# A change to a kernel

A Trainium2 kernel in raw Bass. Each change is traced through the code before it is run; then its result is given, and at the end why.

## The inputs

The reference program's inputs, by name, type and shape:

~~~text
L0_attn_x: float32 [8, 512, 256]
L0_attn_wq: float32 [64, 256]
L0_attn_wk: float32 [64, 256]
L0_attn_wv: float32 [64, 256]
L0_attn_wo: float32 [256, 64]
L0_ffn_gate_w: float32 [8, 256]
L0_ffn_wg: float32 [8, 256, 352]
L0_ffn_wu: float32 [8, 256, 352]
L0_ffn_wd: float32 [8, 352, 256]
L0_ffn_swg: float32 [256, 704]
L0_ffn_swu: float32 [256, 704]
L0_ffn_swd: float32 [704, 256]
L1_attn_Wq: float32 [256, 256]
L1_attn_bq: float32 [256]
L1_attn_Wk: float32 [256, 256]
L1_attn_bk: float32 [256]
L1_attn_Wv: float32 [256, 256]
L1_attn_bv: float32 [256]
L1_attn_Wp: float32 [256, 256]
L1_attn_bp: float32 [256]
L1_ffn_W1: float32 [8, 256, 1024]
L1_ffn_W2: float32 [8, 1024, 256]
L1_ffn_Wg: float32 [256, 8]
L1_ffn_bg: float32 [8]
~~~

## The kernel

This version passes the check below. Parts that the changes do not touch are left out, as marked.

~~~python
import itertools
from contextlib import ExitStack
import concourse.bass as bass
from concourse import mybir
F32 = mybir.dt.float32
F32R = mybir.dt.float32r
BF16 = mybir.dt.bfloat16
I32 = mybir.dt.int32
ALU = mybir.AluOpType
ACT = mybir.ActivationFunctionType
AX = mybir.AxisListType
P = 128
B, N, E = 8, 512, 256
TPB = N // P
NT = B * TPB
EC = E // P
D0 = 64
NX = 8
TOP = (2, 1)
INTER = 352
SI = 704
HID = 1024
NBLK = (NT * TOP[0] + NX - 1, NT * TOP[1] + NX - 1)
NBLK0, NBLK1 = NBLK
H, DH = 16, 16
G = 4
NG = H // G
ROWS_H = 3 * DH
ROWS_S, ROWS_T = 2 * ROWS_H, 2 * ROWS_H + 4
SLOTS = 4
EPS = 1e-5
MASKED = -3.0e38
DC = 3
IC = [P, P, INTER - 2 * P]
SC = [P] * 5 + [SI - 5 * P]
NC = len(SC)
HC = HID // P
CH = 4
BEGIN, LEAD, LAST_STAGE = (0, 1, 2, 4, 6, 8, 10, 12), 10, 10
BM = B - 2
MIX_STEPS = LEAD + NC * BM + 2
ROUTED_AT = BEGIN[-1] + LAST_STAGE + 1
NU = B * NG
PRE = 4 * NG
AGAIN_AT, VALUES_AT = 6, 10
FIRST_STEP = -PRE - 10
TURN_AT = (-11, 43)
EARLY_B = 5
EARLY = (EARLY_B * N - NX * (P - 1)) // P
GATE_AT = [PRE * b + (46 if b in (EARLY_B - 1, B - 1) else 50) for b in range(B)]
PICK_AT = [range(at + 2, at + 4) for at in GATE_AT]
RANKS_AT = [at + 4 for at in GATE_AT]
PLACES_AT = [range(at + 5, at + 7) if b == EARLY_B - 1 else range(at + 5, at + 8) for b, at in enumerate(GATE_AT)]
for b in (B - 2, B - 1):
    PICK_AT[b], RANKS_AT[b], PLACES_AT[b] = [GATE_AT[b] + 1], GATE_AT[b] + 2, [GATE_AT[b] + 3]
LIST_AT = [range(PLACES_AT[EARLY_B - 1][-1] + 1, PLACES_AT[EARLY_B - 1][-1] + 4), PLACES_AT[-1]]
LISTED_AT = [at[-1] for at in LIST_AT]
ROWS_AT = [130, 131, 134, 137, 140, 143, 146, 150, 154, 159, 161, 163]
UP_AT = ROWS_AT[1:] + [165]
DOWN_AT = [135, 138, 141, 144, 147, 152, 156, 160, 162, 164, 166, 168]
LATE_AT = LISTED_AT[1] + 9
ROWS_AT += [LATE_AT - 1] + [LATE_AT + 2 * k for k in range(NBLK1 - EARLY - 1)]
UP_AT += [LATE_AT + 2 * k for k in range(NBLK1 - EARLY)]
DOWN_AT += [LATE_AT + 2 * k + 3 for k in range(NBLK1 - EARLY)]
PIECES_AT = [[LISTED_AT[0] + 1 + n for n in range(EARLY_B * TPB // CH)],
             [LISTED_AT[1] + 1 + n // 2 for n in range(NT // CH)]]
FETCH_AT = [PIECES_AT[0][-1] + 2 + k for k in range(3)] + [at - 4 for at in ROWS_AT[3:EARLY]]
FETCH_AT += [max(at - 4, PIECES_AT[1][-1] + 2) for at in ROWS_AT[EARLY:]]
LAST_STEP = DOWN_AT[-1] + 3
LATER_AT, LATER_END = (-24, -22, -20, -18, -10, -6, -5, -4, -3, -2, -1, 0), 1
def due(step, k):
    return [b for b in range(B) if BEGIN[b] + k == step]
def chunk(step, k):
    n = step - LEAD - k
    return [divmod(n, NC)] if 0 <= n < NC * BM else []
def unit(step, first, n):
    u, i = divmod(step - first, 4)
    return [(u, i)] if 0 <= u < NU and i < n else []
def batch(step, first, n=1):
    b, i = divmod(step - first, PRE)
    return [(b, i)] if 0 <= b < B and i < n else []
def spread(step, at):
    return [(b, n) for n, first in enumerate(at) for b, _ in batch(step, first)]
def qk_due(step):
    return spread(step, (-9, -7, -1, 1))
def v_due(step):
    return spread(step, (-8, -2, 0, 4))
def residual_due(step):
    return spread(step, (29, 35))
def blocks_at(step, at, behind=0):
    return [k for k in range(NBLK1) if at[k] + behind == step]
def piece(step, behind=0):
    return [(i, n) for i in range(2) for n, at in enumerate(PIECES_AT[i]) if at + behind == step]
def later(step, behind=0):
    at = (LATER_AT + (LATER_END,))[behind:]
    return [(BM + n // NC, n % NC) for n in range(len(LATER_AT)) if at[n] == step]
def window(i):
    return max(i - 1, 0) * P, min(i + 2, TPB) * P
def norm_numbers():
    number = {}
    for step in range(MIX_STEPS):
        for k, norm in ((7, 1), (0, 0)):
            for b in due(step, k):
                number[norm, b] = len(number)
    for step in range(FIRST_STEP, LAST_STEP):
        for first, norm in ((36, 3), (-15, 2)):
            for b, _ in batch(step, first):
                number[norm, b] = len(number)
    return number
NORM = norm_numbers()
def build(nc, a, out):
    ctx = ExitStack()
    with ctx:
        def sb(name, shape, dt=F32):
            return ctx.enter_context(nc.sbuf_tensor(name, shape, dt))
        def sem(name):
            return ctx.enter_context(nc.semaphore(name))
        X = sb("X", [P, NT, E])
        ARENA = 32768
        arena_at = nc.sbuf_base
        arena = sb("arena", [P, ARENA])
        def over(name, word, shape, dt):
            return nc.alloc_sbuf_tensor_at(name, shape, dt, offset=arena_at + 4 * word)
# ... lines 124 to 130 left out
        before = sb("before", [P, P])
# ... lines 132 to 159 left out
        normed = [nc.dram_tensor(f"normed{l}", [NT * P, E], F32, kind="Internal").ap() for l in range(2)]
        resid = nc.dram_tensor("resid", [NT * P, E], F32, kind="Internal").ap()
        results = nc.dram_tensor("results", [NBLK0 * P, E], F32, kind="Internal").ap()
        strips = nc.dram_tensor("strips", [2, 2, H // 2, 3, DH, N], F32, kind="Internal").ap()
        psum = ctx.enter_context(nc.psum_tensor("psum", [P, 8, 512], F32))
        def carve(t, at, *shape):
            n = 1
            for s in shape:
                n *= s
            v = t[:, at:at + n]
            names = "abcd"[:len(shape)]
            if len(shape) > 1:
                v = v.rearrange(f"p ({' '.join(names)}) -> p {' '.join(names)}",
                                **{k: s for k, s in zip(names, shape)})
            return v
# ... lines 175 to 198 left out
        PAD = 2 * NT * P
# ... lines 200 to 237 left out
        heads = lambda v: v.rearrange("p (h d) -> p h d", d=DH)
        scale = (3.0 / D0) ** 0.5
        ident_made, iota_made, rows_made, consts_made = (
            sem(n) for n in ("ident_made", "iota_made", "rows_made", "consts_made"))
# ... lines 242 to 269 left out
        (pads_zeroed, key_pads_made, pads_made, moe_added, bias_added, v_made, hi_made, lo_made, maxima_placed,
         mx_made, maxima_made, p_exped, p_masked, less_made, shift_made, oT_made, rec_made, o_made, oT2_made, proj_added) = (
            sem(n) for n in (
                "pads_zeroed", "key_pads_made", "pads_made", "moe_added", "bias_added", "v_made", "hi_made", "lo_made",
                "maxima_placed", "mx_made", "maxima_made", "p_exped", "p_masked", "less_made", "shift_made", "oT_made", "rec_made",
                "o_made", "oT2_made", "proj_added"))
        aTs_read, pieces_read, count_made, masks_zeroed, token_step = (
            sem(n) for n in ("aTs_read", "pieces_read", "count_made", "masks_zeroed", "token_step"))
        block = ctx.enter_context(nc.Block())
        done, bank_of, in_bank = {}, {}, {}
        fills = [0] * 8
        def emptied(kind, *k):
# ... lines 282 to 295 left out
            if kind == "out":
                b, h = k
                return a_added, 2 * b + h + 1
            if kind == "up":
                b, c, u = k
                return (sil_made, aTs_made)[u], b * NC + c + 1
            if kind == "y":
                return s_added, k[0] + 1
            if kind == "counts":
                return route_step, SLOTS_AT
            if kind == "invert":
                return tokens_made, 1
            if kind == "ranks":
                return counted, k[0] + 1
            if kind == "list":
                return tokens_listed, k[0] + 1
            if kind == "rows":
                l, b = k
                return xsT_made[l], b + 1
            if kind == "up0":
                b, u = k
                return (sil0_made, hsil_made)[u], b + 1
            if kind == "h0":
                return aT0_made, k[0] + 1
            if kind == "down0":
                return y_made[0], k[0] + 1
            if kind == "scores":
                u, i, hd = k
                return mx_made, (u * TPB + i) * G + hd + 1
            if kind == "again":
                u, j, hd = k
                return p_exped, (u * TPB + j) * 2 + hd // 2 + 1
            if kind == "maxima":
                return maxima_placed, G // 2 * (k[0] + 1)
            if kind == "values":
                return oT_made, k[0] + 1
            if kind == "o":
                return o_made, k[0] + 1
            if kind == "qk":
                return lo_made, qk_number(*k) + 1
            if kind == "v":
                b, t = k
                return v_made, TPB * b + t + 1
            if kind == "project":
                b, c = k
                return oT2_made, 2 * b + c + 1
            if kind == "residual":
                b, half = k
                return proj_added, 2 * b + half + 1
            if kind == "up1":
                return h_made, k[0] + 1
            if kind == "down1":
                return y_made[1], k[0] + 1
            raise KeyError(kind)
        def fill(e, key, bk):
            if bk in in_bank:
                e.wait_ge(*emptied(*in_bank[bk]))
            fills[bk] += 1
            in_bank[bk], bank_of[key], done[key] = key, bk, (bank_full[bk], fills[bk])
        turns = {}
        def next_of(ring):
            n = turns.get(ring, 0)
            turns[ring] = n + 1
            return ring[n % len(ring)]
        def qk_number(b, c, i):
            return 4 * b + 2 * c + i
        PLACED, KEPT = 3, 3
        H_RING = ((2, 3), (4, 5))
        def a_ring(s):
            return (6, 7) if s >= LEAD else (6, 7, 0, 1, 2, 3, 4, 5)
        LIST_BANK, LIST_UNITS = (2, 3), range((LISTED_AT[0] + 2) // 4, (PIECES_AT[0][-1] + 1) // 4 + 1)
        AGAIN = (3, 4)
        Y_BANKS, LATER_Y, LATER_RING = (0, 1), (2, 5), ((0, 1), (3, 4))
        def m_ring(s):
            return (5, 6, 7) if s > LATER_END else (6, 7)
        def pT(u, j):
            return pT_slots[(u * TPB + j) % 5]
        def s_ring(u):
            return (0, 1) if u in (0, *LIST_UNITS) else (0, 1, 2)
        def xn_slot(norm, b):
            return NORM[norm, b] % 2
        def norm_number(norm, b):
            return NORM[norm, b] - 2 * B
        def wait_stored(e, norm, b):
            n = NORM[norm, b]
            before_it = [k for k, m in NORM.items() if m < n and m % 2 == n % 2 and k[0] in (1, 3)]
            if before_it and before_it[-1][0] == 3:
                e.wait_ge(tokens_kept[before_it[-1][1]], 16 * 2)
            elif before_it:
                e.wait_ge(normed_kept[n % 2], 16 * len(before_it))
        HOT_AT, SLOTS_AT, SLOT_AT, EXPERT_AT = 17, 33, 39, 42
        COUNTS_STEP, PIECES_STEP = 5, 13
        ROUTE_AT, INVERT_AT = 2048, 0
        V_NAMES = ("lg", "sc", "eq", "cand", "hot0", "hot1", "tot", "incl")
        route_tiles = {n: carve(work, ROUTE_AT + 256 * i, NT, NX) for i, n in enumerate(V_NAMES)}
        hot_r = [carve(work, INVERT_AT + i * CH * P // 2, CH * P // 2).bitcast(BF16)
                 .rearrange("p (t r) -> p t r", t=CH) for i in range(4)]
        HOT_B = CH * 3 * NBLK0 // 2
        hot_b = [carve(work, INVERT_AT + 4 * CH * P // 2 + i * HOT_B, HOT_B).bitcast(BF16)
                 .rearrange("p (t k b) -> p t k b", t=CH, k=3) for i in range(4)]
        def pe_turn_batch(e, norm, b, ring, halves=range(EC)):
            s = xn_slot(norm, b)
            e.wait_ge(xn_made, NORM[norm, b] + 1)
            for c in halves:
                bk = next_of(ring)
                fill(e, ("turn", norm, b, c), bk)
                for t in range(TPB):
                    m = e.transpose(psum[:, bk, t * P:(t + 1) * P], xn[:, s, t, c * P:(c + 1) * P], ident[:, :])
                m.then_inc(bank_full[bk], 1)
        def pe_gate(e, l, b, src, norm, ring):
            e.wait_ge(xnT_act, NORM[norm, b] + 1)
            e.wait_ge(xnT_dve, NORM[norm, b] + 1)
            bk = next_of(ring)
            fill(e, ("gate", l, b), bk)
            for t in range(TPB):
                for c in range(EC):
                    m = e.matmul(psum[:, bk, t * NX:(t + 1) * NX], src[:, c, t * P:(t + 1) * P], w_gate[:, l, c, :],
                                 start=(c == 0), stop=(c == EC - 1))
            m.then_inc(bank_full[bk], 1)
# ... lines 415 to 433 left out
        def pe_energy(e, b, ring):
            bk = next_of(ring)
            fill(e, ("energy", b), bk)
            e.wait_ge(kv_made, b + 1)
            for t in range(TPB):
                m = e.matmul(psum[0:D0, bk, 0:D0], kv_sb[:, b % 2, t, D0:2 * D0], kv_sb[:, b % 2, t, 0:D0],
                             start=(t == 0), stop=(t == TPB - 1))
            m.then_inc(bank_full[bk], 1)
        def pe_fold(e, b, ring):
            bk = next_of(ring)
            fill(e, ("fold", b), bk)
            e.wait_ge(en_made, b + 1)
            e.matmul(psum[0:D0, bk, 0:E], en_sb[0:D0, b % 2, :], w_o, start=True, stop=True).then_inc(bank_full[bk], 1)
        def pe_out0(e, b, ring):
            e.wait_ge(ew_made, b + 1)
            e.wait_ge(q_made, b + 1)
            for h in range(TPB // 2):
                bk = next_of(ring)
                fill(e, ("out", b, h), bk)
                for u in range(2):
                    t = 2 * h + u
                    m = e.matmul(psum[:, bk, u * E:(u + 1) * E], qT_sb[0:D0, b % 4, t * P:(t + 1) * P],
                                 ew_sb[0:D0, b % 2, :], start=True, stop=True)
                m.then_inc(bank_full[bk], 1)
# ... lines 458 to 481 left out
        def pe_shared_down(e, b, c, banks):
# ... lines 483 to 487 left out
            for t in range(TPB):
                m = e.matmul(psum[:, banks[t // 2], (t % 2) * E:(t % 2 + 1) * E], aT_s[0:w, q, t * P:(t + 1) * P], sdn[0:w, c, :],
                             start=(c == 0 and t % 2 == 0), stop=(c == NC - 1 and t % 2 == 1), skip_group_check=True)
                if c == NC - 1 and t % 2 == 1:
                    m.then_inc(bank_full[banks[t // 2]], 1)
                elif c < NC - 1 and t == TPB - 1:
                    m.then_inc(aTs_read, 1)
        def pe_counts(e, ring):
            bk = next_of(ring)
            fill(e, ("counts",), bk)
            e.wait_ge(route_step, HOT_AT)
            flat = route_tiles["eq"].rearrange("p t x -> p (t x)")
            e.matmul(psum[:, bk, 0:256], before[:, :], flat, start=True, stop=True)
            e.matmul(psum[:, bk, 256:512], ones[:, :], flat, start=True, stop=True).then_inc(bank_full[bk], 1)
        def pe_piece(e, n, ring):
# ... lines 503 to 508 left out
            for t in range(CH):
                m = e.matmul(psum[:, bk, 0:3 * NBLK0], hot_r[n % 4][:, t, :],
                             hot_b[n % 4][:, t, :, :].rearrange("p k b -> p (k b)"),
                             start=(n == 0 and t == 0), stop=(n == last and t == CH - 1))
            if n == last:
                m.then_inc(bank_full[bk], 1)
            else:
                m.then_inc(pieces_read, 1)
        def pe_mix(e):
# ... lines 518 to 546 left out
        def pe_turn_rows(e, l, b, xs, bk):
            fill(e, ("rows", l, b), bk)
            e.wait_ge(rows_got[b % 3], 16 * (b // 3 + 1 + (ROWS_BEFORE[b % 3] if l else 0)))
            for c in range(EC):
                m = e.transpose(psum[:, bk, c * P:(c + 1) * P], xs[:, b % 3, c * P:(c + 1) * P], ident[:, :])
            m.then_inc(bank_full[bk], 1)
        ROWS_BEFORE = [len(range(i, NBLK0, 3)) for i in range(3)]
# ... lines 554 to 635 left out
        def pe_maxima(e, u, ring):
            bk = next_of(ring)
            fill(e, ("maxima", u), bk)
            e.wait_ge(maxima_made, 2 * (u + 1))
            for t in range(TPB):
                m = e.transpose(psum[0:32 + G, bk, t * P:(t + 1) * P],
                                max_parts[:, t, :, :].rearrange("p a r -> p (a r)")[:, 0:32 + G].bitcast(F32), ident[:, :])
            m.then_inc(bank_full[bk], 1)
        def pe_values(e, u, ring):
            b, g = divmod(u, NG)
            bk = next_of(ring)
            fill(e, ("values", u), bk)
            for j in range(TPB):
                lo, hi = window(j)
                e.wait_ge(v_made, TPB * b + j + 1)
                e.wait_ge(p_masked, u * TPB + j + 1)
                for hh in range(G):
                    m = e.matmul(psum[32 * hh:32 * hh + 32, bk, lo:hi], v32[:, b % 2, j, G * g + hh, :],
                                 pT(u, j)[:, hh, 0:hi - lo], start=(j == 0), stop=(j == TPB - 1), skip_group_check=True)
            m.then_inc(bank_full[bk], 1)
        def pe_out_rows(e, u, ring):
            bk = next_of(ring)
            fill(e, ("o", u), bk)
            e.wait_ge(oT_made, u + 1)
            for t in range(TPB):
                m = e.transpose(psum[:, bk, t * P:(t + 1) * P], oT[:, t * P:(t + 1) * P], ident[:, :])
            m.then_inc(bank_full[bk], 1)
# ... lines 663 to 676 left out
        def pe_v(e, b, t, ring):
            xs = NORM[2, b] % 2
            bk = next_of(ring)
            fill(e, ("v", b, t), bk)
            for k in range(EC):
                m = e.matmul(psum[:, bk, 0:E], xnT[:, xs, k, t * P:(t + 1) * P], w_qkv[:, k, 2 * E:3 * E],
                             start=(k == 0), stop=(k == EC - 1))
            m.then_inc(bank_full[bk], 1)
        def pe_project(e, b, c, ring):
            bk = next_of(ring)
            fill(e, ("project", b, c), bk)
            e.wait_ge(o_made, NG * (b + 1))
            for t in range(TPB):
                m = e.transpose(psum[:, bk, t * P:(t + 1) * P], o[:, t, c * P:(c + 1) * P], ident[:, :])
            m.then_inc(bank_full[bk], 1)
        def pe_residual(e, b, half, t, ring):
            if t == 0:
                fill(e, ("residual", b, half), next_of(ring))
                e.wait_ge(oT2_made, 2 * (b + 1))
            bk = bank_of["residual", b, half]
            at = (2 * half + t) * P
            for c in range(EC):
                m = e.matmul(psum[:, bk, t * E:(t + 1) * E], oT2[:, c, at:at + P], w_p[:, c, :],
                             start=(c == 0), stop=(c == EC - 1))
            if t == 1:
                m.then_inc(bank_full[bk], 1)
        def pe_ranks(e, b, ring):
            bk = next_of(ring)
            fill(e, ("ranks", b), bk)
            n = TPB * NX
            e.wait_ge(picked, b + 1)
            e.matmul(psum[:, bk, 0:n], before[:, :], chosen[:, :, 1:], start=True, stop=False, skip_group_check=True)
            m = e.matmul(psum[:, bk, 0:n], ones[:, :], sums[:, :, 0:TPB], start=False, stop=True, skip_group_check=True)
            if b in (EARLY_B - 1, B - 1):
                m = e.matmul(psum[:, bk, n:n + NX], ones[:, :], sums[:, :, TPB], start=False, stop=True,
                             skip_group_check=True)
            m.then_inc(bank_full[bk], 1)
# ... lines 714 to 727 left out
        def pe_up1(e, k):
            e.wait_ge(xsT_made[1], k + 1)
            e.wait_ge(w1_got[k % 2], 16 * (k // 2 + 1))
            for u in range(2):
                fill(e, ("up1", k, u), u)
                for q in range(N // P):
                    at = u * N + q * P
                    for c in range(EC):
                        m = e.matmul(psum[:, u, q * P:(q + 1) * P], w1_now[k % 2][:, c, at:at + P],
                                     xsT1[:, k % 2, c * P:(c + 1) * P], start=(c == 0), stop=(c == EC - 1))
                m.then_inc(bank_full[u], 1)
        def pe_down1(e, k, ring):
            bk = next_of(ring)
            fill(e, ("down1", k), bk)
            e.wait_ge(h_made, k + 1)
            e.wait_ge(w2_got[k % 2], 16 * (k // 2 + 1))
            for c in range(HC):
                m = e.matmul(psum[:, bk, 0:E], hT1[:, k % 2, c * P:(c + 1) * P], w2_now[k % 2][:, c, :],
                             start=(c == 0), stop=(c == HC - 1))
            m.then_inc(bank_full[bk], 1)
        def pe_attention(e):
            for s in range(FIRST_STEP, LAST_STEP):
                ring = m_ring(s)
                for half in range(2):
# ... lines 752 to 762 left out
                    if half == 0:
                        for u, _ in unit(s, 4, 1):
                            pe_maxima(e, u, ring)
                    else:
                        for u, _ in unit(s, VALUES_AT, 1):
                            pe_values(e, u, ring)
                        for u, _ in unit(s, VALUES_AT + 3, 1):
                            pe_out_rows(e, u, ring)
                        for b, t in v_due(s):
# ... lines 772 to 793 left out
        def _(e):
            pe_mix(e)
            pe_experts0(e)
            pe_attention(e)
        def keep_normed(e, l, b):
            norm = (1, 3)[l]
            s = xn_slot(norm, b)
            e.wait_ge(xn_made, NORM[norm, b] + 1)
            e.dma_start(normed[l].rearrange("(b t p) c -> p b t c", p=P, t=TPB)[:, b, :, :],
                        xn[:, s, :, :]).then_inc(tokens_kept[b] if l else normed_kept[s], 16)
        def keep_residual(e, b):
            e.wait_ge(proj_added, 2 * (b + 1))
            e.dma_start(resid.rearrange("(b t p) c -> p b t c", p=P, t=TPB)[:, b, :, :],
                        X[:, b * TPB:(b + 1) * TPB, :]).then_inc(tokens_kept[b], 16)
        def act_turned(e, norm, b, dst):
            e.wait_ge(*done["turn", norm, b, 0])
            e.activation(dst, psum[:, bank_of["turn", norm, b, 0], :], ACT.Copy).then_inc(xnT_act, 1)
        def xnT_free(e, norm, b):
            before_it = [k for k, n in NORM.items() if n == NORM[norm, b] - 2]
            if norm == 0 and b >= 2:
                e.wait_ge(*done["q0", b - 2])
            if norm in (2, 3) and before_it[0][0] == 2:
                e.wait_ge(*done["v", before_it[0][1], TPB - 1])
                e.wait_ge(*done["qk", before_it[0][1], EC - 1, 1])
            if norm in (2, 3) and before_it[0][0] == 3:
                e.wait_ge(*done["gate", 1, before_it[0][1]])
        def act_mix(e):
# ... lines 821 to 828 left out
            for s in range(MIX_STEPS):
                for b in due(s, 9):
                    act_turned(e, 1, b, xnT_all[:, b, 0, :])
                for b in due(s, 5):
# ... lines 833 to 835 left out
                    e.activation(ew_sb[0:D0, b % 2, :], psum[0:D0, bank_of["fold", b], 0:E], ACT.Copy,
                                 scale=scale).then_inc(ew_made, 1)
                for b in due(s, 4):
                    if b >= 2:
# ... lines 840 to 853 left out
                if s == ROUTED_AT:
                    e.wait_ge(route_step, 2)
                    e.activation(route_tiles["sc"], route_tiles["lg"], ACT.Exp).then_inc(exp_made, 1)
        def act_silu(e, b, c):
            n = b * NC + c
            if n >= 2:
                e.wait_ge(aTs_made, n - 1)
            e.wait_ge(*done["up", b, c, 0])
            at = SC[c] if c == NC - 1 else 0
            e.activation(sil[0:SC[c], n % 2, :], psum[at:at + SC[c], bank_of["up", b, c, 0], :],
                         ACT.Silu).then_inc(sil_made, 1)
        def act_turned_rows(e, l, b, xsT):
            if b >= 2:
                e.wait_ge(*done["up0" if l == 0 else "up1", b - 2, 1])
            e.wait_ge(*done["rows", l, b])
            e.activation(xsT[:, b % 2, :], psum[:, bank_of["rows", l, b], 0:E], ACT.Copy).then_inc(xsT_made[l], 1)
# ... lines 870 to 882 left out
        def act_attention(e):
# ... lines 884 to 886 left out
            for s in range(FIRST_STEP, LAST_STEP):
                for k in blocks_at(s, ROWS_AT, 1):
                    act_turned_rows(e, 1, k, xsT1)
                for k in blocks_at(s, UP_AT, 1):
                    act_hidden1(e, k)
                for u, j in unit(s, AGAIN_AT, 4):
                    act_exp(e, u, j, 0)
                for norm, first in ((2, TURN_AT[0]), (3, TURN_AT[1])):
                    for b, _ in batch(s, first):
                        xnT_free(e, norm, b)
                        act_turned(e, norm, b, xnT[:, NORM[norm, b] % 2, 0, :])
                for u, _ in unit(s, VALUES_AT + 1, 1):
                    if u > 0:
                        e.wait_ge(*done["o", u - 1])
                    e.wait_ge(*done["values", u])
                    e.activation(oT, psum[:, bank_of["values", u], :], ACT.Copy).then_inc(oT_made, 1)
                for u, j in unit(s, AGAIN_AT, 4):
                    act_exp(e, u, j, 1)
                for b, t in qk_due(s):
# ... lines 906 to 908 left out
                for b, _ in batch(s, 28):
                    act_projected(e, b, 0)
                    act_projected(e, b, 1)
                for first, norm in ((-14, 2), (37, 3)):
                    for b, i in batch(s, first, 2):
                        act_norm(e, norm, b, (2 * i, 2 * i + 1))
                        if norm == 3 and b >= B - 2 and i == 1:
                            keep_residual(e, b)
                            keep_normed(e, 1, b)
                for b, c in later(s):
                    act_silu(e, b, c)
        def act_norm(e, norm, b, tiles):
            n, s = NORM[norm, b], xn_slot(norm, b)
            if tiles[0] == 0:
                e.wait_ge(shift_made, norm_number(norm, b) + 1)
                last = [k for k, m in NORM.items() if m == n - 2][0]
                e.wait_ge(*done["turn", *last, EC - 1])
                wait_stored(e, norm, b)
            for t in tiles:
                i = b * TPB + t
                m = e.activation(xn[:, s, t, :], X[:, i, :], ACT.Identity, bias=shift[:, i:i + 1], scale=rstd[:, i:i + 1])
            if tiles[-1] == TPB - 1:
                m.then_inc(xn_made, 1)
        def act_exp(e, u, j, half):
            w = window(j)[1] - window(j)[0]
            if half == 0 and u == 0 and j == 0:
                e.wait_ge(moe_added, 2 * TPB)
            n = u * TPB + j
            if half == 0 and n >= 5:
                e.wait_ge(*done["values", (n - 5) // TPB])
            bk = bank_of["again", u, j, 2 * half]
            for i in range(2):
                e.wait_ge(*done["again", u, j, 2 * half + i])
            if w > 2 * P:
                src = psum[:, bk:bk + 2, 0:w]
            else:
                src = psum[:, bk, :].rearrange("p (h n) -> p h n", h=2)
            e.activation(pT(u, j)[:, 2 * half:2 * half + 2, 0:w], src, ACT.Exp, scale=1.0 / E ** 0.5).then_inc(p_exped, 1)
        def act_place_maxima(e, u):
            if u >= SLOTS:
                e.wait_ge(*done["again", u - SLOTS, TPB - 1, G - 1])
            e.wait_ge(*done["maxima", u])
            for half in range(G // 2):
                e.activation(qT[ROWS_S:ROWS_T, u % SLOTS, half, :], psum[32 * half:32 * half + G, bank_of["maxima", u], :],
                             ACT.Copy).then_inc(maxima_placed, 1)
        def act_projected(e, b, c):
            if c == 0 and b > 0:
                e.wait_ge(*done["residual", b - 1, 1])
            e.wait_ge(*done["project", b, c])
            e.activation(oT2[:, c, :], psum[:, bank_of["project", b, c], :], ACT.Copy).then_inc(oT2_made, 1)
        def act_high(e, b, c, i):
            if EC * b + c > 0:
                e.wait_ge(strips_kept[i], 16 * KEPT * (EC * b + c))
            if qk_number(b, c, i) == 0:
                e.wait_ge(bias_loaded, 16 * 4)
            e.wait_ge(*done["qk", b, c, i])
            e.activation(hi[:, i, :], psum[:, bank_of["qk", b, c, i], :], ACT.Identity,
                         bias=b_qk[:, i, c:c + 1]).then_inc(hi_made, 1)
        def act_hidden1(e, k):
            if k >= 2:
                e.wait_ge(*done["down1", k - 2])
            e.wait_ge(*done["up1", k, 1])
            e.activation(hT1[:, k % 2, :], psum[:, 0:2, :].rearrange("p a n -> p (a n)"),
                         ACT.Gelu_apprx_tanh).then_inc(h_made, 1)
        @block.scalar
        def _(e):
            act_mix(e)
            act_experts0(e)
            act_attention(e)
        n_stats = [0]
        def dve_stats(e, t):
            n = n_stats[0]
            n_stats[0] += 1
            e.bn_stats(stats[:, t % (2 * TPB), :], X[:, t, :]).then_inc(stats_made, 1)
        def dve_scale(e, norm, b):
            ts = range(b * TPB, (b + 1) * TPB)
            n = NORM[norm, b]
            e.wait_ge(stats_made, n_stats[0])
            for t in ts:
                m = e.bn_aggr(mv[:, t, :], stats[:, t % (2 * TPB), :])
            m.then_inc(mv_made, 1)
            e.wait_ge(mv_made, n + 1)
            s = slice(b * TPB, (b + 1) * TPB)
            if norm >= 2:
                e.tensor_scalar(less[:, s], mv[:, s, 0], -1.0, None, ALU.mult).then_inc(less_made, 1)
            e.tensor_scalar(veps[:, s], mv[:, s, 1], EPS, None, ALU.add).then_inc(veps_made, 1)
# ... lines 995 to 1007 left out
        def dve_turned(e, norm, b, dst):
            e.wait_ge(*done["turn", norm, b, 1])
            e.tensor_copy(dst, psum[:, bank_of["turn", norm, b, 1], :]).then_inc(xnT_dve, 1)
        def dve_gate(e, b):
            e.wait_ge(*done["gate", 0, b])
            e.tensor_copy(logits[:, b * TPB:(b + 1) * TPB, :],
                          psum[:, bank_of["gate", 0, b], 0:TPB * NX].rearrange("p (t x) -> p t x", x=NX)
                          ).then_inc(logits_made, 1)
        def dve_consts(e):
            e.wait_ge(iota_made, 1)
            e.tensor_copy(count[:, :], iota_i[:, :]).then_inc(count_made, 1)
            e.wait_ge(rows_made, 1)
            e.tensor_copy(row_no[:, :], token_of[:, 0, 0:1])
            e.memset(restart[:, :, :], 1.0).then_inc(count_made, 1)
            e.wait_ge(count_made, 2)
            e.memset(restart[:, :, 0:1], 0.0)
            e.tensor_scalar(blk_first[:, :], blk_no[:, 0:NT], float(P), None, ALU.mult)
            e.tensor_scalar(descending[:, :], blk_no[:, 0:NX], -1.0, float(NX), ALU.mult, ALU.add).then_inc(consts_made, 1)
        def dve_mix(e):
            dve_consts(e)
            finder = dve_find(e)
            for s in range(MIX_STEPS):
# ... lines 1030 to 1067 left out
                if s >= ROUTED_AT:
                    for _ in range(4 if s < ROUTED_AT + 12 else 2):
                        next(finder, None)
            for _ in finder:
                pass
        def dve_hidden(e, b, c):
            n, w = b * NC + c, SC[c]
            if n >= 3:
                b3, c3 = divmod(n - 3, NC)
                if c3 == NC - 1:
                    e.wait_ge(*done["y", b3, 1])
                else:
                    e.wait_ge(aTs_read, b3 * (NC - 1) + c3 + 1)
            e.wait_ge(sil_made, n + 1)
            e.wait_ge(*done["up", b, c, 1])
            e.tensor_tensor(aT_s[0:w, n % 3, :], sil[0:w, n % 2, :], psum[0:w, bank_of["up", b, c, 1], :],
                            ALU.mult).then_inc(aTs_made, 1)
        def dve_shared_add(e, b, banks):
            t0 = b * TPB
            for i in range(2):
                e.wait_ge(*done["y", b, i])
            rows = X[:, t0:t0 + TPB, :].rearrange("p (a t) c -> p a (t c)", a=2)
            for i in range(2):
                m = e.tensor_tensor(rows[:, i, :], rows[:, i, :], psum[:, banks[i], :], ALU.add)
            m.then_inc(s_added, 1)
        n_route = [0]
        def dve_route(e):
            top, nblk, at = TOP[0], NBLK0, ROUTE_AT
            v = route_tiles
            sm = lambda i: small[:, i, :]
            wide = lambda s: s.rearrange("p (t o) -> p t o", o=1).broadcast_to([P, NT, NX])
            each = lambda s: s.rearrange("p (o x) -> p o x", o=1).broadcast_to([P, NT, NX])
            def then(instruction):
                n_route[0] += 1
                instruction.then_inc(route_step, 1)
                e.wait_ge(route_step, n_route[0])
# ... lines 1104 to 1106 left out
            yield
            then(e.tensor_tensor(v["lg"], logits[:, :, :], wide(sm(0)), ALU.subtract))
            yield
            e.wait_ge(exp_made, 1)
# ... lines 1111 to 1113 left out
            yield
            then(e.tensor_tensor(v["sc"], v["sc"], wide(sm(2)), ALU.mult))
            yield
            for j in range(top):
                hot = v[f"hot{j}"]
                then(e.tensor_reduce(sm(3 + j), v["sc"], AX.X, ALU.max))
                yield
                then(e.tensor_tensor(v["eq"], v["sc"], wide(sm(3 + j)), ALU.is_equal))
                yield
                then(e.tensor_tensor(v["cand"], v["eq"], each(descending[:, :]), ALU.mult))
# ... lines 1124 to 1200 left out
        def dve_invert(e):
            part = small[:, 0:4, :]
            for i in range(2):
                e.wait_ge(normed_kept[i], 16 * sum(n % 2 == i for (m, _), n in NORM.items() if m == 1))
            for j in range(TOP[0]):
                ints = [part[:, i, :].bitcast(I32) for i in range(2)]
# ... lines 1207 to 1240 left out
        def dve_find(e):
            yield from dve_route(e)
            yield from dve_invert(e)
        n_picks = [0]
        def dve_link(e, instruction):
            n_picks[0] += 1
            n = n_picks[0]
            instruction.then_inc(pick_step, 1)
            yield
            e.wait_ge(pick_step, n)
        def dve_no_tokens(e):
            e.memset(jump[:, NX - 1:NX], float(PAD))
            e.memset(max_parts[:, :, :, :].bitcast(F32), 0.0)
            e.memset(chosen[:, :, 0:1], 0.0)
            e.memset(restart1, 1.0).then_inc(so_far_made, 1)
            e.wait_ge(so_far_made, 1)
            e.memset(restart1.rearrange("p (x t) -> p x t", x=NX)[:, :, 0:1], 0.0).then_inc(so_far_made, 1)
# ... lines 1258 to 1318 left out
        def dve_list_piece(e, i, n):
# ... lines 1320 to 1328 left out
            if m >= 2:
                e.wait_ge(ones_read, m - 1 if i == 0 else max(m - 2, len(PIECES_AT[0]) - 1))
            e.tensor_tensor(one_r[m % 2], repeat(count[:, :]), spread(places[:, 0, ts], P), ALU.is_equal)
            e.tensor_tensor(one, repeat(block_row[:, 0:w]), spread(places[:, 1, ts], w), ALU.is_equal).then_inc(one_hot_made, 1)
# ... lines 1333 to 1350 left out
        def dve_result(e, k):
            if k >= 3:
                e.wait_ge(out_kept[k % 3], 16 * (k // 3))
            e.wait_ge(xrow_got[k % 4], 16 * (k // 4 + 1))
            e.wait_ge(*done["down1", k])
            e.tensor_tensor(y1[:, k % 3, :], psum[:, bank_of["down1", k], 0:E], xr1[:, k % 4, :],
                            ALU.add).then_inc(y_made[1], 1)
# ... lines 1358 to 1441 left out
        def got_slot(t, j):
            if t < TPB:
                return first_got[:, 2 * t + j, :], gathered[2 * t + j], 16
            k = 2 * (t - TPB) + j
            return c_got[:, k % 4, :], gathered[k % 4], 16 * (k // 4 + 2)
        def dve_add_fetched(e, t, j):
            src, got, n = got_slot(t, j)
            if j == 0:
                e.wait_ge(s_added, t // TPB + 1)
            else:
                e.wait_ge(moe_added, 2 * t + 1)
            e.wait_ge(got, n)
            e.scalar_tensor_tensor(X[:, t, :], src, top_w[:, j, t:t + 1], X[:, t, :], ALU.mult,
                                   ALU.add).then_inc(moe_added, 1)
        def dve_v(e, b, t):
            if t == 0:
                e.wait_ge(pads_made, 1)
                if b >= 2:
                    e.wait_ge(*done["values", NG * (b - 2) + NG - 1])
                if b == 0:
                    e.wait_ge(bias_loaded, 16 * 4)
            e.wait_ge(*done["v", b, t])
            e.tensor_tensor(v32[:, b % 2, t, :, 0:DH], heads(psum[:, bank_of["v", b, t], 0:E]), heads(b_v[:, :]),
                            ALU.add).then_inc(v_made, 1)
        def dve_low(e, b, c, i):
            e.wait_ge(hi_made, qk_number(b, c, i) + 1)
            e.scalar_tensor_tensor(lo[:, i, :], psum[:, bank_of["qk", b, c, i], :], b_qk[:, i, c:c + 1],
                                   hi[:, i, :].bitcast(F32), ALU.add, ALU.subtract).then_inc(lo_made, 1)
        def dve_mask(e, u, i, hd):
            b, g = divmod(u, NG)
            lo_key, hi_key = window(i)
            w, off, n = hi_key - lo_key, i * P - lo_key, (u * TPB + i) * G + hd
            at = w * (hd % 2) if w <= 2 * P else 0
            if n >= 2:
                e.wait_ge(mx_made, n - 1)
            e.wait_ge(*done["scores", u, i, hd])
            e.tensor_tensor_reduce(
                masked[:, n % 2, 0:w], psum[:, bank_of["scores", u, i, hd], at:at + w], mask[:, P - off:P - off + w], 1.0,
                MASKED, ALU.add, ALU.max, mx[:, b % 2, i, G * g + hd:G * g + hd + 1]).then_inc(mx_made, 1)
        def dve_maxima(e, u):
            b, g = divmod(u, NG)
            m_in = mx[:, b % 2, :, G * g:G * g + G].rearrange("p t (a h) -> p t a h", a=G // 2)
            high, low = (max_parts[:, :, :, 0:G].rearrange("p t a (h s) -> p t a h s", s=2)[:, :, :, :, s] for s in range(2))
            if u > 0:
                e.wait_ge(*done["maxima", u - 1])
            e.wait_ge(mx_made, (u + 1) * TPB * G)
            e.tensor_scalar(high, m_in, -1.0, None, ALU.mult).then_inc(maxima_made, 1)
            e.wait_ge(maxima_made, 2 * u + 1)
            e.scalar_tensor_tensor(low, m_in, -1.0, high.bitcast(F32), ALU.mult, ALU.subtract).then_inc(maxima_made, 1)
        def dve_out_rows(e, u):
            b, g = divmod(u, NG)
            v = psum[:, bank_of["o", u], :].rearrange("p (t h f) -> p t h f", t=TPB, h=G)
            if g == 0 and b > 0:
                e.wait_ge(*done["project", b - 1, 1])
            if u > 0:
# ... lines 1497 to 1503 left out
        def dve_residual(e, b, half):
            t0 = b * TPB + 2 * half
            e.wait_ge(bias_added, b + 1)
            e.wait_ge(*done["residual", b, half])
            e.tensor_tensor(X[:, t0:t0 + 2, :].rearrange("p t c -> p (t c)"), X[:, t0:t0 + 2, :].rearrange("p t c -> p (t c)"),
                            psum[:, bank_of["residual", b, half], :], ALU.add).then_inc(proj_added, 1)
        @block.vector
        def _(e):
            dve_mix(e)
            dve_experts0(e)
            dve_attention(e)
# ... lines 1515 to 1532 left out
        def pool_scale(e, norm, b):
            s = slice(b * TPB, (b + 1) * TPB)
            e.wait_ge(veps_made, NORM[norm, b] + 1)
            e.tensor_tensor(rstd[:, s], veps[:, s], minus_half[:, s], ALU.pow).then_inc(rstd_made, 1)
            if norm >= 2:
                e.wait_ge(less_made, norm_number(norm, b) + 1)
                e.wait_ge(rstd_made, NORM[norm, b] + 1)
                e.tensor_tensor(shift[:, s], less[:, s], rstd[:, s], ALU.mult).then_inc(shift_made, 1)
        def pool_rows(e, l, b, xs, n=NT * P):
            if b >= 3:
                e.wait_ge(*done["rows", l, b - 3])
            e.indirect_dma_start(out=xs[:, b % 3, :], out_offset=None, in_=normed[l][0:n, :],
                                 in_offset=bass.IndirectOffsetOnAxis(ap=token_of[:, l, b:b + 1], axis=0)
                                 ).then_inc(rows_got[b % 3], 16)
        def pool_experts0(e):
            e.wait_ge(tokens_made, 1)
            for s in (B - 2, B - 1):
                e.wait_ge(*done["energy", s])
            for i in range(2):
                e.wait_ge(normed_kept[i], 16 * sum(n % 2 == i for (m, _), n in NORM.items() if m == 1))
            for b in range(NBLK0):
                pool_rows(e, 0, b, xs0)
                if b % 4 == 0 and 0 < b < 4 * SLOTS:
                    e.wait_ge(rows_got[b % 3], 16 * (b // 3 + 1))
                    pool_key_pads(e, b // 4 - 1)
        def pool_fetch(e, t, j):
            dst, got, _ = got_slot(t, j)
            if t == 0 and j == 0:
                for i in range(3):
                    e.wait_ge(result_kept[i], 16 * len(range(i, NBLK0, 3)))
                e.wait_ge(*done["down0", NBLK0 - 1])
            n = 2 * t + j
            if t >= TPB:
                e.wait_ge(moe_added, n - 3)
            e.indirect_dma_start(out=dst, out_offset=None, in_=results,
                                 in_offset=bass.IndirectOffsetOnAxis(ap=slot_of[:, j, t:t + 1], axis=0)
                                 ).then_inc(got, 16)
        def pool_key_pads(e, i):
            if i == 0:
                for k in range(2):
                    e.wait_ge(*done["y", BM - 1, k])
                e.wait_ge(*done["gate", 0, B - 1])
            ones_at = kz[i][ROWS_S:ROWS_T, :, :]
            e.memset(kz[i][0:ROWS_S, :, :].bitcast(F32), 0.0)
            e.memset(ones_at.bitcast(F32), 1.0).then_inc(pads_zeroed, 1)
            e.wait_ge(pads_zeroed, i + 1)
            e.affine_select(out=ones_at[:, 0::2, :], in_=ones_at[:, 0::2, :].bitcast(F32), compare_op=ALU.is_ge, fill=0.0, base=1,
                            pattern=[[0, G // 2], [0, N]], channel_multiplier=-1)
            e.affine_select(out=ones_at[:, 1::2, :], in_=ones_at[:, 1::2, :].bitcast(F32), compare_op=ALU.is_ge, fill=0.0, base=-2,
                            pattern=[[0, G // 2], [0, N]], channel_multiplier=1).then_inc(key_pads_made, 1)
            e.wait_ge(key_pads_made, i + 1)
        def pool_value_pads(e):
            e.wait_ge(moe_added, 2 * TPB)
            e.memset(v32[:, :, :, :, DH + 1:], 0.0)
            e.memset(v32[:, :, :, :, DH:DH + 1], 1.0).then_inc(pads_made, 1)
        def pool_attention(e):
            for s in range(FIRST_STEP, LAST_STEP):
                for b, _ in batch(s, -12):
                    t0 = b * TPB
                    e.wait_ge(xn_made, NORM[2, b] + 1)
                    if b == 0:
                        e.wait_ge(bias_loaded, 16 * 4)
                    e.tensor_tensor(X[:, t0:t0 + TPB, :], X[:, t0:t0 + TPB, :],
                                    b_p[:, :].rearrange("p (o c) -> p o c", o=1).broadcast_to([P, TPB, E]),
                                    ALU.add).then_inc(bias_added, 1)
                for u, j in unit(s, AGAIN_AT, 4):
                    w = window(j)[1] - window(j)[0]
                    e.wait_ge(p_exped, (u * TPB + j + 1) * 2)
                    if j > 0:
                        m = e.affine_select(out=pT(u, j)[:, :, 0:P], in_=pT(u, j)[:, :, 0:P], compare_op=ALU.is_ge, fill=0.0,
                                            base=0, pattern=[[0, G], [1, P]], channel_multiplier=-1)
                    if j < TPB - 1:
                        m = e.affine_select(out=pT(u, j)[:, :, w - P:w], in_=pT(u, j)[:, :, w - P:w], compare_op=ALU.is_ge,
                                            fill=0.0, base=0, pattern=[[0, G], [-1, P]], channel_multiplier=1)
                    m.then_inc(p_masked, 1)
                for b, i in batch(s, -PRE - 10, 2 * TPB):
                    pool_fetch(e, b * TPB + i // 2, i % 2)
                if s == -13:
                    pool_value_pads(e)
                    e.wait_ge(pads_made, 1)
                    pool_key_pads(e, SLOTS - 1)
                for first, norm in ((-15, 2), (36, 3)):
                    for b, _ in batch(s, first):
                        pool_scale(e, norm, b)
                for k in blocks_at(s, FETCH_AT):
                    pool_rows1(e, k)
                for k in blocks_at(s, UP_AT):
                    pool_residual1(e, k)
                for k in blocks_at(s, DOWN_AT, 2):
                    pool_out(e, k)
        def pool_rows1(e, k):
            if k in (0, EARLY):
                e.wait_ge(tokens_listed, 1 if k == 0 else 2)
                for b in range(EARLY_B) if k == 0 else range(EARLY_B, B):
                    e.wait_ge(tokens_kept[b], 16 * 2)
            pool_rows(e, 1, k, xs1, early_rows(k))
        def early_rows(k):
            return (EARLY_B if k < EARLY else B) * N
        def pool_residual1(e, k):
            if k == 0:
                e.wait_ge(moe_added, 2 * NT)
            if k >= 4:
                e.wait_ge(y_made[1], k - 3)
            e.indirect_dma_start(out=xr1[:, k % 4, :], out_offset=None, in_=resid[0:early_rows(k), :],
                                 in_offset=bass.IndirectOffsetOnAxis(ap=token_of[:, 1, k:k + 1], axis=0)
                                 ).then_inc(xrow_got[k % 4], 16)
        def pool_out(e, k):
            e.wait_ge(y_made[1], k + 1)
            e.indirect_dma_start(out=out_rows, out_offset=bass.IndirectOffsetOnAxis(ap=token_out[:, k:k + 1], axis=0),
                                 in_=y1[:, k % 3, :], in_offset=None, bounds_check=NT * P - 1,
                                 oob_is_err=False).then_inc(out_kept[k % 3], 16)
        @block.gpsimd
        def _(e):
            pool_consts(e)
            for (norm, b), n in NORM.items():
                if norm < 2:
                    pool_scale(e, norm, b)
            pool_experts0(e)
            pool_attention(e)
        def sp_keep(e, b, c, i):
            m = EC * b + c
            if m >= 2:
                for u in (2 * m - 4, 2 * m - 3):
                    e.wait_ge(qk_placed[u % SLOTS], 16 * PLACED * (u // SLOTS + 1))
            e.wait_ge(hi_made, qk_number(b, c, i) + 1)
            e.wait_ge(lo_made, qk_number(b, c, i) + 1)
            for part, src in enumerate(((hi, hi, lo), (hi, lo, hi))[i]):
                e.dma_start(strips[m % 2, i, :, part, :, :], src[:, i, :].bitcast(F32)).then_inc(strips_kept[i], 16)
        def sp_place(e, u):
            slot, m, h0 = u % SLOTS, u // 2, G * (u % 2)
            if u < SLOTS:
                e.wait_ge(key_pads_made, max(u + 1, SLOTS - 1))
            if u >= SLOTS:
                e.wait_ge(*done["again", u - SLOTS, TPB - 1, G - 1])
            for i in range(2):
                e.wait_ge(strips_kept[i], 16 * KEPT * (m + 1))
# ... lines 1669 to 1675 left out
        def sp_first_weights(e, k):
            if k in (0, EARLY):
                e.wait_ge(experts_listed, 1 if k == 0 else 2)
            if k == 0:
                e.wait_ge(*done["again", NU - 3, TPB - 1, G - 1])
            if k == 1:
                e.wait_ge(*done["values", NU - 2])
            if k >= 2:
                e.wait_ge(*done["up1", k - 2, 1])
            x = e.value_load(blk_expert[0:1, 1, k:k + 1], min_val=0, max_val=NX - 1)
            e.dma_start(w1_now[k % 2].rearrange("p c n -> p (c n)"),
                        a["w1"][bass.ds(x, 1), :, :].rearrange("x p n -> p (x n)")).then_inc(w1_got[k % 2], 16)
        def sp_second_weights(e, k):
            if k < 2:
                e.wait_ge(*done["again", (NU - 4, NU - 2)[k], TPB - 1, G - 1])
            else:
                e.wait_ge(*done["down1", k - 2])
            x = e.value_load(blk_expert[0:1, 1, k:k + 1], min_val=0, max_val=NX - 1)
            e.dma_start(w2_now[k % 2].rearrange("p c n -> p (c n)"),
                        a["w2"][bass.ds(x, 1), :, :].rearrange("x p n -> p (x n)")).then_inc(w2_got[k % 2], 16)
# ... lines 1696 to 1742 left out
def kernel(**inputs):
# ... lines 1744 to 1763 left out
    aps = {k[3:]: nc.dram_tensor(k, v.shape, mybir.dt.from_np(v.dtype), kind="ExternalInput").ap()
           for k, v in arrays.items()}
    out = nc.dram_tensor("out", arrays["in_x"].shape, F32, kind="ExternalOutput").ap()
# ... lines 1767 to 1769 left out
~~~

## The check

Each version is built for the chip and then run in the instruction-level simulator with its race detector on. The run must end, and the outputs must be finite and agree with the reference within bounds. A version can fail by a data race, a semaphore race, a deadlock, NaN or inf, wrong values, a read of memory that it has not written, or a refusal by the build. The simulator fills memory that was never written with NaN and refuses most reads of bytes that still belong to an earlier tile.

## Change 1, to the kernel above

~~~diff
--- before.py
+++ after.py
@@ -42,7 +42,7 @@
 ROUTED_AT = BEGIN[-1] + LAST_STAGE + 1
 NU = B * NG
 PRE = 4 * NG
-AGAIN_AT, VALUES_AT = 6, 10
+AGAIN_AT, VALUES_AT = 6, 11
 FIRST_STEP = -PRE - 10
 TURN_AT = (-11, 43)
 EARLY_B = 5
~~~

### Trace

1. The diff has one hunk: `VALUES_AT` goes from 10 to 11. In the printed code this moves three calls one step later. `pe_values` runs at step 4u+11, the ScalarE `oT` copy at 4u+12 (`VALUES_AT + 1`), and `pe_out_rows` at 4u+14 (`VALUES_AT + 3`). It touches the `m_ring` banks, `pT_slots`, `oT`, `oT_made`, `o_made` and v32 lifetimes. `AGAIN_AT` stays 6. Other uses of the name may sit in left-out lines of pe_attention and dve_attention.

2. Sizes. `unit(s, AGAIN_AT, 4)` puts `act_exp(u, j)` at step 6+4u+j, that is step 6+n with n = 4u+j. `NU` = 32, so n runs 0..127. The five `pT` slots rotate by n % 5, and Pool masks n in the same step.

3. Could a later values pass read an overwritten `pT` slot? `act_exp` has `if half == 0 and n >= 5: e.wait_ge(*done["values", (n - 5) // TPB])`. n=5 reuses slot 0, which n=0 filled for unit 0, and it waits for values of unit 0. n=8 reuses slot 3 and waits for unit 0; n=9 waits for unit 1. The waits follow data, not steps, so no slot is overwritten early.

4. That wait must also be reachable. Unit 0's values were issued at PE step 10, and n=5 is at step 11. Now both are at step 11. Likewise n=9 is at step 15 with unit 1's values at 15, and n=125 at 131 with unit 30's values at 131. Every unit but the last meets this coincidence.

5. What does `pe_values(0)` need? It needs `p_masked` up to 4, hence exponentials n=0..3 (steps 6 to 9), and `v_made` up to 4. None of these depends on n=5. The call is blocked only by what precedes it in TensorE's stream.

6. What does TensorE do for n=5? u=1, j=1 gives `window(1)` = (0, 384), so w = 384 > 256. `act_exp` then reads `psum[:, bk:bk + 2, 0:w]`: each pair of heads takes two banks. `AGAIN = (3, 4)` offers only two, so heads 0 and 1 occupy banks 3 and 4, and heads 2 and 3 need them again. `fill` then waits on `emptied("again", 1, 1, 0)`, which is `p_exped` at (4+1)*2+0+1 = 11. The body of pe_again is left out, so its use of `AGAIN` is read from this constant and from the reader's two-bank slice.

7. The 11th `p_exped` comes from `act_exp(1, 1, 0)`: n=0..4 give 10 increments, and half 0 of n=5 gives the next. That call first waits for `done["values", 0]`. Second-half scores of n=5 therefore cannot be written until TensorE completes values of unit 0.

8. Order inside PE step 11. The loop is `for half in range(2)`, and `pe_values` is in the `else` branch, half 1. The pe_again call is not printed; it lies either in lines 752 to 762, ahead of the branch, or in 772 to 793. Splitting the step in halves matches the two `act_exp` halves on ScalarE. If the call stands ahead of the branch, TensorE in half 1 waits for `p_exped` >= 11 before reaching `pe_values(0)`, while ScalarE holds `act_exp(1, 1, 0)` for that same values pass. The Trainium skill (TensorE) says matmuls start and complete in program order and only LDWEIGHTS is pulled ahead, so the later values matmuls cannot slip past the blocked one.

9. With the old 10 the same loop opened: values of unit 0 came in step 10 after the second half of n=4, whose exponential (n=4 < 5) waits on no values. For n=8 at step 14 the wait named unit 0, done at step 10. So the old number left one step of room, and the new one leaves none.

10. Remaining places. `oT`: the copy waits for `done["o", u - 1]`, issued at 4u+10, ahead of 4u+12. This closes. `pe_project` waits for `o_made` at 4(b+1), and the last `pe_out_rows` of a batch now comes at 16b+26, before `act_projected` at 16b+28. The project and dve_out_rows call steps are left out, so that margin stays open. `v32` reuse waits on `done["values", NG * (b - 2) + NG - 1]`, a data wait that excludes overwriting.

11. Weighing. Memory reuse stays guarded, so no race or stale data shows. The two-engine cycle at n=5 (PE on `p_exped` 11, ScalarE on values 0) is met first, on every schedule, if the second-half again call precedes the values call. That placement is unseen, and the half-step structure points to it. The forecast is a deadlock.

Verdict before the run: it deadlocks (chance of passing: 11 in 100).

### Result

The version deadlocked.

~~~text
DeadlockException: Deadlock detected!
simulate(): machine quiescent with 13 timeline(s) still parked — deadlock:
  Core 0: PE waits for ACT, ACT waits for PE.
  Core 0: PE is stuck at I-7286 (Matmult, kernel.py:632): p_exped (Sem221) is 10 and must be >= 11. ACT I-13032 (Activation, kernel.py:946) would add 1, but comes 1 instruction after I-13031, where ACT is stuck; 245 more instructions would add to it.
  Core 0: ACT is stuck at I-13031 (EventSemaphore, just before kernel.py:946): bank_full7 (Sem166) is 74 and must be >= 75. PE I-7313 (Matmult, kernel.py:653) would add 1, but comes 21 instructions after I-7286, where PE is stuck; 87 more instructions would add to it.
  Core 0: DVE is stuck at I-16429 (CustomDveAnt, kernel.py:1478): bank_full0 (Sem159) is 67 and must be >= 68. PE I-7317 (Matmult, kernel.py:612) would add 1, but comes 24 instructions after I-7286, where PE 
~~~

## Trying a fix

Steps 6 to 8 found it: PE waits for `p_exped` 11, while ACT before `act_exp(1, 1, 0)` waits for `bank_full7` 75, the values of unit 0. The repair can restore one step between `pe_values` and that slot's reuse; moving `AGAIN_AT` does so without reordering ring turns.

~~~diff
--- before.py
+++ after.py
@@ -43,5 +43,5 @@
 NU = B * NG
 PRE = 4 * NG
-AGAIN_AT, VALUES_AT = 6, 11
+AGAIN_AT, VALUES_AT = 7, 11
 FIRST_STEP = -PRE - 10
 TURN_AT = (-11, 43)
~~~

Exponential n now runs at step 7+n, so n=5 falls at 12, after unit 0's values at 11. The printed ScalarE and Pool loops share `AGAIN_AT`; the TensorE call likely does too. The last exponential moves to 134, before the first down product at 135. Slot and weight reuse keeps its data waits. The main risk is the unprinted order of `dve_out_rows` and `pe_project`, where only a step or so remains near 16b+27. Chance of passing: 73 in 100.

The patched version passed the check.

The run confirms that with `AGAIN_AT` at 7 and `VALUES_AT` at 11 the wait cycle is gone and nothing it hid fails the check; the patched version was not run on a chip. This cures the fault without adding a wait. It gives up the extra step that the change put between masking and values: the distance is four again, as in 6 and 10. That TensorE's again call also uses `AGAIN_AT`, and the margin near 16b+27, were guesses at left-out lines.

## Why change 1 failed

The deciding rule is in-order issue plus the code's waits. The Trainium skill (TensorE) says matmuls stay in program order, and its PSUM page calls ScalarE strict FIFO, so a chip would hang too (not run). Before the change, the values pass stood in TensorE's stream one step ahead of the again work whose exponential reuses its slot. No wait supplied that order; the distance between the two constants did.

The trace in hindsight. The trace reached the real cause; steps 6 and 7 decided it, and both hold.

Step 6 inferred the use of `AGAIN` in pe_again from the constant and the reader's slice, and step 8 left open whether its call stands before `pe_values`. The message settles the order at this point: the instruction where PE is stuck comes 21 ahead of the one that would release ScalarE. The project margin left open in step 10 is not settled by the failing run; the patched version, whose values and row steps are the same, ran to its end.

To carry over. When a schedule constant moves one call against another, compute for each data wait the step of its producer and of its consumer. Where the producer's step is not the earlier one, check whether any engine's stream puts a wait on the consumer ahead of the producer.
